# A change to a kernel

A Trainium2 kernel in raw Bass. Each change is traced through the code before it is run; then its result is given, and at the end why.

## The inputs

The reference program's inputs, by name, type and shape:

~~~text
x: float32 [50000, 256]
src: int32 [25000]
dst: int32 [25000]
edge_attr_3: float32 [25000, 3]
L0_gnn_W: float32 [8, 256, 256]
L0_gnn_att_src: float32 [8, 256]
L0_gnn_att_dst: float32 [8, 256]
L0_gnn_bias_gat: float32 [8, 256]
L0_gnn_gate_weights: float32 [8]
L0_gnn_ln_gamma: float32 [256]
L0_gnn_ln_beta: float32 [256]
L0_gnn_Wo: float32 [256, 256]
L0_gnn_bo: float32 [256]
L1_gnn_W1: float32 [3, 128]
L1_gnn_b1: float32 [128]
L1_gnn_W2: float32 [128, 1]
L1_gnn_b2: float32 [1]
L1_gnn_Wc: float32 [256, 256]
L1_gnn_bc: float32 [256]
~~~

## The kernel

This version passes the check below. Parts that the changes do not touch are left out, as marked.

~~~python
from contextlib import ExitStack
import numpy as np
import concourse.bass as bass
from concourse import mybir
FP32 = mybir.dt.float32
FP32R = mybir.dt.float32r
BF16 = mybir.dt.bfloat16
I32 = mybir.dt.int32
ALU = mybir.AluOpType
ACT = mybir.ActivationFunctionType
AX = mybir.AxisListType
P = 128
N = 50000
E = 25000
D = 256
A = D // P
# ... lines 17 to 22 left out
NB = 2 * -(-N // (2 * BLK))
NT = NB * TB
K = 14
C = EP // K
CT = C // P
# ... lines 28 to 31 left out
HUGE = 1.0e30
# ... lines 33 to 35 left out
def pipeline(eng, units, unroll, depth, steps):
    most = max(lag for lag, _ in steps)
    head = unroll * (-(-(most + depth) // unroll))
    whole = units // unroll * unroll
    def peeled(turn):
        for lag, fn in steps:
            g = turn - lag
            if 0 <= g < units:
                fn(g, g % unroll, g // unroll)
    for turn in range(head):
        peeled(turn)
    with eng.Fori(head // unroll, whole // unroll) as j:
        for r in range(unroll):
            for lag, fn in steps:
                fn(j * unroll + (r - lag), (r - lag) % unroll, j + (r - lag) // unroll)
    for turn in range(whole, units + most):
        peeled(turn)
def wait_reuse(eng, sem, count):
    if not isinstance(count, int) or count > 0:
        eng.wait_ge(sem, count)
# ... lines 56 to 61 left out
def build(nc, x, edge_index_cols, edge_dst_cols, edge_next_cols, dst_runs, edge_attr_t,
# ... lines 63 to 73 left out
    with ctx:
        def sb(name, shape, dt=FP32, stack=ctx):
            return stack.enter_context(nc.sbuf_tensor(name, shape, dt))
# ... lines 77 to 80 left out
        bank = [ctx.enter_context(nc.psum_tensor(f"bank{i}", [P, 512], FP32)) for i in range(8)]
# ... lines 82 to 89 left out
        m1_hi = sb("m1_hi", [P, A, D + 2], FP32R)
        m1_lo = sb("m1_lo", [P, A, D + 2], FP32R)
# ... lines 92 to 146 left out
        with ExitStack() as ph:
# ... lines 148 to 180 left out
            with nc.Block() as block:
                @block.gpsimd
                def _(pool):
# ... lines 184 to 203 left out
                    pipeline(pool, EB, SL, SL, [(0, gather)])
                    nc.gpsimd.iota(edge_ids[:, :], pattern=[[P, ET]], base=0, channel_multiplier=1)
                @block.sync
                def _(sp):
                    sp.dma_start(idx_cols[:, :, :], edge_index_cols.rearrange("p (b c) -> p b c", b=EB)).then_inc(s_idx, 16)
                    for to, of in v_loads:
                        sp.dma_start(to, of).then_inc(s_vload, 16)
# ... lines 211 to 223 left out
                    pipeline(sp, EB, SL, SL, [(0, load_attr), (2, store_diff), (4, store_scores)])
# ... lines 225 to 228 left out
                def _(dve):
# ... lines 230 to 234 left out
                    def prepare():
# ... lines 236 to 247 left out
                        link(nc.vector.tensor_scalar(gsh[:, 0:H], gate_bc[:, :], gmax[:, 0:1], None, ALU.subtract))
                        nc.vector.tensor_scalar(gsh[0:SP_ROWS, H:H + 1], gate_rows[0:SP_ROWS, :], gmax[0:SP_ROWS, 0:1], None,
                                                ALU.subtract).then_inc(s_gexp_in, 1)
# ... lines 251 to 263 left out
                    def diff(b, s, q):
                        dve.wait_ge(a_rows[s], 16 * 2 * TB * (q + 1))
                        wait_reuse(dve, a_dps, b - 1)
                        nc.vector.tensor_tensor(df[:, s % 2, :, :], xs[:, s, :, :], xd[:, s, :, :], ALU.subtract
# ... lines 268 to 281 left out
                    pipeline(dve, EB, SL, SL, [(0, diff), (2, evacuate)])
                @block.tensor
                def _(pe):
# ... lines 285 to 317 left out
                    pipeline(pe, EB, SL, SL, [(0, turn), (1, score)])
                @block.scalar
                def _(act):
                    for to, of in mlp_loads:
                        act.dma_start(to, of).then_inc(s_mlpload, 16)
# ... lines 323 to 325 left out
                    def evacuate(b, s, q):
# ... lines 327 to 329 left out
                        nc.scalar.activation(d_t[:, s, 0, :], bank[0][:, :], ACT.Copy)
                        nc.scalar.activation(d_t[:, s, 1, :], bank[1][:, :], ACT.Copy).then_inc(a_dsb, 1)
                        act.wait_ge(a_xps, b + 1)
                        nc.scalar.activation(x_t[:, s, 0, :], bank[2][:, :], ACT.Copy)
                        nc.scalar.activation(x_t[:, s, 1, :], bank[3][:, :], ACT.Copy).then_inc(a_xsb, 1)
# ... lines 335 to 337 left out
                    pipeline(act, EB, 2, 2, [(0, evacuate)])
# ... lines 339 to 374 left out
        with s_ph as ph:
# ... lines 376 to 420 left out
            with nc.Block() as block:
                @block.sync
                def _(sp):
# ... lines 424 to 427 left out
                    for to, of in w_loads:
                        sp.dma_start(to, of).then_inc(s_wts, 16)
# ... lines 430 to 446 left out
                def _(pool):
# ... lines 448 to 478 left out
                    link(nc.gpsimd.tensor_tensor(bc_rest[:, :], bc_one[:, :], bc_16[:, 0, :], ALU.subtract))
                    link(nc.gpsimd.tensor_copy(bc_16[:, 1, :], bc_rest[:, :]))
                    link(nc.gpsimd.tensor_tensor(bc_rest[:, :], bc_rest[:, :], bc_16[:, 1, :], ALU.subtract))
                    nc.gpsimd.tensor_copy(bc_16[:, 2, :], bc_rest[:, :]).then_inc(s_bc, 1)
                    pool.wait_ge(s_mean_sb, 1)
                    for a in range(A):
                        link(nc.gpsimd.tensor_tensor(cwo[:, a, :], wg[:, a, :], means[:, 0, :], ALU.subtract))
                    link(nc.gpsimd.tensor_tensor(out_bias[:, :], bo_row[:, :], means[:, 1, :], ALU.add))
                    pool.wait_ge(s_hi, 1)
                    link(nc.gpsimd.tensor_tensor(w_lo[:, :, :], w_sb[:, :, :], w_hi[:, :, :].bitcast(FP32), ALU.subtract))
                @block.scalar
                def _(act):
                    act.wait_ge(s_pen, 1)
                    nc.scalar.activation(pen_p[0:RP, :], same_p[0:RP, :], ACT.Identity, scale=HUGE, bias=huge_col[0:RP, 0:1]).then_inc(s_pen, 1)
                    nc.scalar.activation(pen_n[0:RP, :], same_n[0:RP, :], ACT.Identity, scale=HUGE, bias=huge_col[0:RP, 0:1]).then_inc(s_pen, 1)
                    nc.scalar.activation(same_bf[:, :], same_p[0:K, :], ACT.Copy).then_inc(s_same_in, 1)
                    act.wait_ge(s_pre_load, 16)
                    nc.scalar.activation(wpre[:, :], wpre[:, :], ACT.Exp, scale=-1.0).then_inc(s_wexp, 1)
                    nc.scalar.activation(w_hi[:, :, :], w_sb[:, :, :], ACT.Copy).then_inc(s_hi, 1)
                    act.wait_ge(s_wot, 2 * A)
                    for a in range(A):
                        last = nc.scalar.activation(wot[:, a, :], bank[6 + a][:, 0:D], ACT.Copy)
# ... lines 501 to 506 left out
                    for i in range(2):
                        last = nc.scalar.activation(means[:, i, :], bank[6 + i][:, 0:D], ACT.Copy)
# ... lines 509 to 512 left out
                def _(dve):
# ... lines 514 to 519 left out
                    def run_scan(to, keep, data, flag, op, back):
                        v = (lambda t: t[0:RP, ::-1]) if back else (lambda t: t[0:RP, :])
                        op1 = ALU.max if op == ALU.add else ALU.add
                        first = -HUGE if op == ALU.add else 0.0
                        link(nc.vector.tensor_tensor_scan(v(to), v(keep), v(data), first, op, op1))
                        link(nc.vector.tensor_copy(carry[0:RP, :], to[0:RP, 0:1] if back else to[0:RP, C - 1:C]))
# ... lines 526 to 534 left out
                        nc.vector.tensor_tensor_scan(chain[:, o], rows[:, wf], rows[:, w], first, op, op1).then_inc(s_carry_in, 1)
                        dve.wait_ge(s_carry, scans[0])
                        link(nc.vector.tensor_copy(carry[0:RP, :], bank[1][0:RP, 0:1]))
                        link(nc.vector.tensor_tensor_scan(v(to), v(keep), v(data), carry[0:RP, 0:1], op, op1))
# ... lines 539 to 553 left out
                    nc.vector.tensor_tensor(run1[0:RP, :], s_edge[0:RP, :], run2[0:RP, :], ALU.subtract).then_inc(s_exp_in, 1)
                    nc.vector.tensor_tensor(work[0:RP, :], s_self[0:RP, :], run2[0:RP, :], ALU.subtract).then_inc(s_exp_in, 1)
# ... lines 556 to 559 left out
                    link(nc.vector.tensor_tensor(work[0:RP, :], run1[0:RP, :], work[0:RP, :], ALU.subtract))
# ... lines 561 to 565 left out
                    for n, (j, m) in enumerate(GRP):
                        dve.wait_ge(s_cols, n + 1)
                        src = bank[2 + n % 2][:, :].rearrange("p (j r) -> p j r", r=P)
                        to = beta_cols_sb[:, :, :].rearrange("p h (k j) -> p j (h k)", j=CT)
                        nc.vector.tensor_copy(to[:, j:j + m, :], src[:, 0:m, 0:RP])
                        src = bank[4 + n % 2][:, :].rearrange("p (j r) -> p j r", r=P)
                        to = deg_inv[:, :].rearrange("p (k j) -> p j k", j=CT)
                        last = nc.vector.tensor_copy(to[:, j:j + m, :], src[:, 0:m, SP_ROWS:RP])
# ... lines 574 to 580 left out
                def _(pe):
# ... lines 582 to 586 left out
                    for n, back in enumerate((False, True, False, True)):
# ... lines 588 to 591 left out
                        at = 2 if back else 0
                        nc.tensor.matmul(bank[1][0:RP, 0:1], chain[0:1, at:at + RP], one[0:1, 0:1], start=True, stop=True
# ... lines 594 to 636 left out
        with ExitStack() as ph:
# ... lines 638 to 648 left out
            with nc.Block() as block:
                @block.sync
                def _(sp):
# ... lines 652 to 663 left out
                    pipeline(sp, EB, 2, 2, [(0, load), (1, load_mask), (4, store)])
# ... lines 665 to 667 left out
                def _(pool):
                    nc.gpsimd.memset(grow[:, :, :, D:ROW], 0.0).then_inc(b_pad, 1)
                    nc.gpsimd.memset(pfx[:, 1, :, BLK - 1:BLK], 0.0).then_inc(b_pad, 1)
                    def split(b, s, q):
                        hold(pool, b_hi, b + 1, pool_gate)
                        hold(pool, b_u, TB * NQ * (b - 1), pool_gate)
                        nc.gpsimd.tensor_tensor(lo[:, s, :, :], dt[:, s, :, :], hi[:, s, :, :].bitcast(FP32), ALU.subtract
# ... lines 675 to 685 left out
                    def finish(b, s, q):
# ... lines 687 to 694 left out
                    pipeline(pool, EB, 2, 2, [(0, split), (1, note_last), (4, finish)])
# ... lines 696 to 698 left out
                def _(act):
                    def split(b, s, q):
                        act.wait_ge(b_load[s], 16 * (q + 1))
                        wait_reuse(act, b_u, TB * NQ * (b - 1))
                        nc.scalar.activation(hi[:, s, :, :], dt[:, s, :, :], ACT.Copy).then_inc(b_hi, 1)
                    def init(b, s, q):
                        for t in range(TB):
                            act.wait_ge(b_u, TB * NQ * b + NQ * t + 1)
                            wait_reuse(act, b_sum, TB * b + t - 1)
                            for h in range(2):
                                last = nc.scalar.activation(acc[:, t % 2, h, :], bank[0][:, h * D:(h + 1) * D], ACT.Copy,
                                                            scale=beta_cols_sb[:, h, bass.ds(b * TB + t, 1)])
                            last.then_inc(b_init, 1)
                    def evacuate(b, s, q):
# ... lines 713 to 715 left out
                        for half in range(2):
                            last = nc.scalar.activation(grow[:, s, 2 * half:2 * half + 2, 0:D],
                                                        bank[6 + half][:, :].rearrange("p (t d) -> p t d", d=D), ACT.Copy)
                        last.then_inc(b_evac, 1)
                    pipeline(act, EB, 2, 2, [(0, split), (1, init), (3, evacuate)])
                @block.vector
                def _(dve):
# ... lines 723 to 756 left out
                    def link(ins):
                        done[0] += 1
                        ins.then_inc(b_prep, 1)
                        dve.wait_ge(b_prep, done[0])
                    link(nc.vector.memset(m1[:, :, D:D + 2], 0.0))
                    link(nc.vector.reduce_sum(wsum[:, 0:A], m1[:, :, 0:D], AX.X))
                    link(nc.vector.reduce_sum(wsum[:, A:A + 1], bgat[:, 0:D], AX.X))
                    link(nc.vector.tensor_scalar(m1[:, :, D], wsum[:, 0:A], -1.0 / D, None, ALU.mult))
                    nc.vector.tensor_scalar(bgat[:, D:D + 1], wsum[:, A:A + 1], -1.0 / D, None, ALU.mult).then_inc(b_bmean, 1)
                    for w, w_up, w_rest in ((m1, m1_hi, m1_lo), (cwo, cwo_hi, cwo_lo)):
                        link(nc.vector.tensor_copy(w_up[:, :, :], w[:, :, :]))
                        link(nc.vector.tensor_tensor(w_rest[:, :, :], w[:, :, :], w_up[:, :, :].bitcast(FP32), ALU.subtract))
                    dve.wait_ge(b_pad, 2)
                    pipeline(dve, EB, 2, 2, [(4, means), (1, accumulate), (2, scan)])
                @block.tensor
                def _(pe):
                    def products(b, s, q):
                        pe.wait_ge(b_hi, b + 1)
                        pe.wait_ge(b_lo, b + 1)
                        for t in range(TB):
                            u = TB * b + t
                            e = slice(t * P, (t + 1) * P)
                            for n in range(NQ):
                                w = slice(2 * n * D, 2 * (n + 1) * D)
                                if n == 0:
                                    wait_reuse(pe, b_init, u)
                                else:
                                    wait_reuse(pe, b_acc, 6 * (u - 1) + 2 * n)
                                for a in range(A):
                                    nc.tensor.matmul(bank[n][:, :], hi[:, s, a, e], w_hi[:, a, w], start=a == 0, stop=False)
                                    nc.tensor.matmul(bank[n][:, :], hi[:, s, a, e], w_lo[:, a, w], start=False, stop=False)
                                    last = nc.tensor.matmul(bank[n][:, :], lo[:, s, a, e], w_hi[:, a, w], start=False,
                                                            stop=a == A - 1)
                                last.then_inc(b_u, 1)
                    def transpose(b, s, q):
                        pe.wait_ge(b_sum, TB * (b + 1))
                        wait_reuse(pe, b_scan, b)
                        for t in range(TB):
                            for a in range(A):
                                last = nc.tensor.transpose(bank[4 + a][:, t * P:(t + 1) * P],
                                                           gsum[:, s, t, a * P:(a + 1) * P], ident[:, :])
                        last.then_inc(b_gt, 1)
                    def back(b, s, q):
                        pe.wait_ge(b_scan, b + 1)
                        wait_reuse(pe, b_evac, b)
                        for t in range(TB):
                            for a in range(A):
                                at = (t % 2) * D + a * P
                                last = nc.tensor.transpose(bank[6 + t // 2][:, at:at + P],
                                                           pfx[:, s, a, t * P:(t + 1) * P], ident[:, :])
                        last.then_inc(b_back, 1)
                    pipeline(pe, EB, 2, 2, [(1, products), (2, transpose), (3, back)])
        c_x = [sem(f"c_x{s}") for s in range(SL)]
        c_last = sem("c_last")
        c_last_rest = sem("c_last_rest")
        c_lidx = sem("c_lidx")
        c_fill = sem("c_fill")
        c_tmpl = sem("c_tmpl")
        c_rows = [sem(f"c_rows{s}") for s in range(SL)]
        c_xb = sem("c_xb")
        c_dinv = sem("c_dinv")
        c_xt = sem("c_xt")
        c_xt_hi = sem("c_xt_hi")
        c_xt_lo = sem("c_xt_lo")
        c_res = sem("c_res")
        c_res_sb = sem("c_res_sb")
        c_var = sem("c_var")
        c_rt = sem("c_rt")
        c_rt_hi = sem("c_rt_hi")
        c_rt_lo = sem("c_rt_lo")
        c_o = sem("c_o")
        c_std = sem("c_std")
        c_rstd = sem("c_rstd")
        c_y = sem("c_y")
        c_mv2 = sem("c_mv2")
        c_agg2 = sem("c_agg2")
        c_std2 = sem("c_std2")
        c_rstd2 = sem("c_rstd2")
        c_shift = sem("c_shift")
        c_fin = sem("c_fin")
# ... lines 837 to 848 stand in the diff
        def blocks(eng, depth, steps):
            most = max(lag for lag, _ in steps)
            head = SL * (-(-(most + depth) // SL))
            whole = NB // SL * SL
            assert whole < NB
            def peeled(turn):
                for lag, fn in steps:
                    g = turn - lag
                    if 0 <= g < NB:
                        fn(g, g % SL, g // SL, g == NB - 1)
            for turn in range(head):
                peeled(turn)
            with eng.Fori(head // SL, whole // SL) as j:
                for r in range(SL):
                    for lag, fn in steps:
                        fn(j * SL + (r - lag), (r - lag) % SL, j + (r - lag) // SL, False)
            for turn in range(whole, NB + most):
                peeled(turn)
        with ExitStack() as ph:
            xin = sb("xin", [P, SL, TB, D], stack=ph)
            xb = sb("xb", [P, SL, TB, D], stack=ph)
            lidx = sb("lidx", [P, SL, TB], I32, stack=ph)
            fill = sb("fill", [P, TB, ROW], stack=ph)
            gin = sb("gin", [P, SL, TB, ROW], stack=ph)
            xt_hi = sb("xt_hi", [P, 4, A, P], FP32R, stack=ph)
            xt_lo = sb("xt_lo", [P, 4, A, P], FP32R, stack=ph)
            res = sb("res", [P, 4, D + 1], stack=ph)
            squares = sb("squares", [P, 2, D], stack=ph)
            ssq = sb("ssq", [P, SL, TB], stack=ph)
            rt_hi = sb("rt_hi", [P, RT, A, P], FP32R, stack=ph)
            rt_lo = sb("rt_lo", [P, RT, A, P], FP32R, stack=ph)
            y = sb("y", [P, SL, TB, D], stack=ph)
            xo = sb("xo", [P, SL, TB, ROW], stack=ph)
            st2 = sb("st2", [P, 4, 6], stack=ph)
            mv2 = sb("mv2", [P, SL, TB, 2], stack=ph)
            rstd = sb("rstd", [P, SL, TB], stack=ph)
            rstd2 = sb("rstd2", [P, SL, TB], stack=ph)
            shift = sb("shift", [P, SL, TB], stack=ph)
            with nc.Block() as block:
                @block.sync
                def _(sp):
                    def load(b, s, q, last):
                        hold(sp, c_xb, b + 1 - SL, sp_gate)
                        hold(sp, c_xt, TB * (b + 1 - SL), sp_gate)
                        sp.dma_start(xin[:, s, :, :], node_rows(x, b, D, last)).then_inc(c_x[s], 16)
                        if isinstance(b, int) and b == 0:
                            for b0, b1, done in ((0, SL, c_last), (SL, NB - 1, c_last_rest)):
                                sp.dma_start(last_sb[:, b0:b1, :], last_of[b0 * BLK:b1 * BLK, :]
                                             .rearrange("(b p t) o -> p b (t o)", p=P, t=TB)).then_inc(done, 16)
                            sp.dma_start(last_sb[:, NB - 1, :], last_of[LAST_BASE:N, :].rearrange("(p t) o -> p (t o)", p=P)
                                         ).then_inc(c_last_rest, 16)
                    def store(b, s, q, last):
                        hold(sp, c_fin, TB * (b + 1), sp_gate)
                        hold(sp, c_dinv, b + 1, sp_gate)
                        if last:
                            hold(sp, c_out[s - 1], 16 * (q + 1), sp_gate)
                        sp.dma_start(node_rows(x1_tab, b, ROW, last), xo[:, s, :, :]).then_inc(c_out[s], 16)
                    blocks(sp, SL, [(0, load), (OUT_BEHIND, store)])
                    for s in range(SL):
                        hold(sp, c_out[s], 16 * len(range(s, NB, SL)), sp_gate)
                @block.gpsimd
                def _(pool):
                    nc.gpsimd.memset(xo[:, :, :, D:ROW], 0.0).then_inc(c_tmpl, 1)
                    nc.gpsimd.memset(fill[:, :, D:ROW], 0.0).then_inc(c_tmpl, 1)
                    hold(pool, c_tmpl, 2, pool_gate)
                    nc.gpsimd.memset(fill[:, :, D + 1:D + 2], 1.0).then_inc(c_tmpl, 1)
                    nc.gpsimd.tensor_copy(fill[:, :, 0:D + 1], bgat[:, :].unsqueeze(1).to_broadcast([P, TB, D + 1])).then_inc(c_tmpl, 1)
                    hold(pool, c_tmpl, 4, pool_gate)
                    def gather(b, s, q, last):
                        hold(pool, c_fill, b + 1, pool_gate)
                        if isinstance(b, int):
                            pool.wait_ge(c_last, 16)
                            if b >= SL:
                                pool.wait_ge(c_last_rest, 32)
                        hold(pool, c_rows[s], 16 * TB * q, pool_gate)
                        nc.gpsimd.tensor_copy(lidx[:, s, :], last_sb[:, bass.ds(b, 1), :].rearrange("p o t -> p (o t)")
                                              ).then_inc(c_lidx, 1)
                        hold(pool, c_lidx, b + 1, pool_gate)
                        for t in range(TB):
                            nc.gpsimd.indirect_dma_start(
                                out=gin[:, s, t, :], out_offset=None, in_=gat_tab[:, :],
                                in_offset=bass.IndirectOffsetOnAxis(ap=lidx[:, s, t:t + 1], axis=0),
                                bounds_check=EP - 1, oob_is_err=False).then_inc(c_rows[s], 16)
                    def residual(b, s, q, last):
                        hold(pool, c_x[s], 16 * (q + 1), pool_gate)
                        hold(pool, c_y, TB * (b + 1 - SL), pool_gate)
                        nc.gpsimd.tensor_tensor(xb[:, s, :, :], xin[:, s, :, :],
                                                out_bias[:, :].unsqueeze(1).to_broadcast([P, TB, D]), ALU.add).then_inc(c_xb, 1)
                    def factor(b, s, q, last):
                        hold(pool, c_rows[s], 16 * TB * (q + 1), pool_gate)
                        hold(pool, c_out[s], 16 * q, pool_gate)
                        nc.gpsimd.tensor_copy(xo[:, s, :, D:D + 1], gin[:, s, :, D + 1:D + 2]).then_inc(c_dinv, 1)
                    blocks(pool, SL, [(3, factor), (0, gather), (2, residual)])
                @block.tensor
                def _(pe):
# ... lines 944 to 952 stand in the diff
                        pe.wait_ge(c_xt_hi, g + 1)
                        pe.wait_ge(c_xt_lo, g + 1)
                        wait_reuse(pe, c_res_sb, g - 1)
                        for a in range(A):
                            to = bank[2 + r % 2][:, 0:D + 2]
                            nc.tensor.matmul(to, xt_hi[:, r % 4, a, :], m1_hi[:, a, :], start=a == 0, stop=False)
                            nc.tensor.matmul(to, xt_hi[:, r % 4, a, :], m1_lo[:, a, :], start=False, stop=False)
                            last = nc.tensor.matmul(to, xt_lo[:, r % 4, a, :], m1_hi[:, a, :], start=False, stop=a == A - 1)
# ... lines 961 to 969 stand in the diff
                        pe.wait_ge(c_rt_hi, g + 1)
                        pe.wait_ge(c_rt_lo, g + 1)
                        wait_reuse(pe, c_y, g - 1)
                        for a in range(A):
                            to = bank[6 + r % 2][:, 0:D]
                            nc.tensor.matmul(to, rt_hi[:, r % RT, a, :], cwo_hi[:, a, :], start=a == 0, stop=False)
                            nc.tensor.matmul(to, rt_hi[:, r % RT, a, :], cwo_lo[:, a, :], start=False, stop=False)
                            last = nc.tensor.matmul(to, rt_lo[:, r % RT, a, :], cwo_hi[:, a, :], start=False, stop=a == A - 1)
                        last.then_inc(c_o, 1)
                    pipeline(pe, NT, U, 2, [(0, x_transpose), (RES_LAG, residual), (RT_LAG, res_transpose), (OUT_LAG, project)])
                @block.scalar
                def _(act):
                    def refill(s):
                        nc.scalar.activation(gin[:, s, :, :], fill[:, :, :], ACT.Copy).then_inc(c_fill, 1)
                    def refill_used(g, r, q):
                        if r % TB == TB - 1:
                            s = r // TB
                            act.wait_ge(c_res_sb, g + 1)
                            act.wait_ge(c_dinv, SL * q + s + 1)
                            refill(s)
                    act.wait_ge(c_tmpl, 4)
                    for s in range(SL):
                        refill(s)
# ... lines 993 to 1004 stand in the diff
                        wait_reuse(act, c_var, g - 1)
                        nc.scalar.activation(squares[:, r % 2, :], res[:, r % 4, 0:D], ACT.Square, bias=res[:, r % 4, D:D + 1],
                                             accum_out=ssq[:, r // TB, r % TB:r % TB + 1]).then_inc(c_var, 1)
                    def std(g, r, q):
                        if r % TB == TB - 1:
                            s = r // TB
                            act.wait_ge(c_var, g + 1)
                            wait_reuse(act, c_y, g + 1 - U)
                            nc.scalar.activation(rstd[:, s, :], ssq[:, s, :], ACT.Sqrt, scale=1.0 / D, bias=eps_col[:, 0:1]
                                                 ).then_inc(c_std, 1)
                    def std2(g, r, q):
                        if r % TB == TB - 1:
                            s = r // TB
                            act.wait_ge(c_agg2, g + 1)
                            nc.scalar.activation(rstd2[:, s, :], mv2[:, s, :, 1], ACT.Sqrt, bias=eps_col[:, 0:1]).then_inc(c_std2, 1)
                    def finish(g, r, q):
                        s, t = r // TB, r % TB
                        if t == 0:
                            act.wait_ge(c_shift, SL * q + s + 1)
# ... lines 1024 to 1036 stand in the diff
                        dve.wait_ge(c_res, g + 1)
                        if t == 0:
                            dve.wait_ge(c_rows[s], 16 * TB * (q + 1))
                        wait_reuse(dve, c_rt, g - 3)
                        wait_reuse(dve, c_var, g - 3)
                        nc.vector.tensor_tensor(res[:, r % 4, :], gin[:, s, t, 0:D + 1], bank[2 + r % 2][:, 0:D + 1], ALU.add
# ... lines 1043 to 1049 stand in the diff
                            s = r // TB
                            dve.wait_ge(c_std, SL * q + s + 1)
                            nc.vector.reciprocal(rstd[:, s, :], rstd[:, s, :]).then_inc(c_rstd, 1)
                    def add_residual(g, r, q):
                        s, t = r // TB, r % TB
                        dve.wait_ge(c_o, g + 1)
                        if t == 0:
                            dve.wait_ge(c_rstd, SL * q + s + 1)
                            dve.wait_ge(c_xb, SL * q + s + 1)
                            wait_reuse(dve, c_fin, g + TB - U)
                        nc.vector.scalar_tensor_tensor(y[:, s, t, :], bank[6 + r % 2][:, 0:D], rstd[:, s, t:t + 1],
                                                       xb[:, s, t, :], ALU.mult, ALU.add).then_inc(c_y, 1)
                    def stats2(g, r, q):
                        dve.wait_ge(c_y, g + 1)
                        nc.vector.bn_stats(st2[:, r % 4, :], y[:, r // TB, r % TB, :]).then_inc(c_mv2, 1)
                    def aggregate2(g, r, q):
                        hold(dve, c_mv2, g + 1, dve_gate)
                        if r % TB == 0:
                            hold(dve, c_shift, SL * (q - 1) + r // TB + 1, dve_gate)
                        nc.vector.bn_aggr(mv2[:, r // TB, r % TB, :], st2[:, r % 4, :]).then_inc(c_agg2, 1)
                    def scale2(g, r, q):
                        if r % TB == TB - 1:
                            s = r // TB
                            dve.wait_ge(c_std2, SL * q + s + 1)
                            nc.vector.reciprocal(rstd2[:, s, :], rstd2[:, s, :]).then_inc(c_rstd2, 1)
                    def shifts2(g, r, q):
                        if r % TB == TB - 1:
                            s = r // TB
# ... lines 1078 to 1086 stand in the diff
        d_scaled = sem("d_scaled")
        d_t_ps = sem("d_t_ps")
        d_scan = sem("d_scan")
        d_back = sem("d_back")
        d_evac = sem("d_evac")
        d_fac = sem("d_fac")
        d_pad = sem("d_pad")
        d_out = [sem(f"d_out{s}") for s in range(2)]
        d_mask = [sem(f"d_mask{s}") for s in range(SL)]
        with ExitStack() as ph:
            mask = sb("mask_d", [P, SL, BLK], BF16, stack=ph)
            idx = sb("idx_d", [P, SL, TB], I32, stack=ph)
            xr = sb("xr", [P, SL, TB, ROW], stack=ph)
            coef = sb("coef", [P, 2, TB], stack=ph)
            scaled = sb("scaled", [P, 2, TB, D], stack=ph)
            pfx = sb("pfx_d", [P, 2, A, BLK], stack=ph)
            trow = sb("trow", [P, 2, TB, ROW], stack=ph)
            with nc.Block() as block:
                @block.gpsimd
                def _(pool):
                    def gather(b, s, q):
                        hold(pool, d_scaled, TB * (b + 1 - SL), pool_gate)
                        nc.gpsimd.tensor_copy(idx[:, s, :], idx_cols[:, bass.ds(b, 1), 0:TB].rearrange("p o c -> p (o c)")
                                              ).then_inc(d_idx, 1)
                        hold(pool, d_idx, b + 1, pool_gate)
                        for t in range(TB):
                            nc.gpsimd.indirect_dma_start(
                                out=xr[:, s, t, :], out_offset=None, in_=x1_tab[:, :],
                                in_offset=bass.IndirectOffsetOnAxis(ap=idx[:, s, t:t + 1], axis=0),
                                bounds_check=N - 1, oob_is_err=False).then_inc(d_rows[s], 16)
                    pipeline(pool, EB, SL, SL, [(0, gather)])
                @block.vector
                def _(dve):
                    def coefficient(b, s, q):
                        dve.wait_ge(d_rows[s], 16 * TB * (q + 1))
                        wait_reuse(dve, d_scaled, TB * (b - 1))
                        nc.vector.tensor_tensor(coef[:, s % 2, :], beta_cols_sb[:, H, bass.ds(b * TB, TB)], xr[:, s, :, D], ALU.mult
                                                ).then_inc(d_coef, 1)
                    def scan(b, s, q):
                        dve.wait_ge(d_mask[s], 16 * (q + 1))
                        dve.wait_ge(d_t_ps, b + 1)
                        wait_reuse(dve, d_back, b - 1)
                        wait_reuse(dve, d_scan, b)
                        for a in range(A):
                            last = nc.vector.tensor_tensor_scan(
                                pfx[:, s % 2, a, :], mask[:, s, :], bank[a][:, :],
                                pfx[:, 1 - s % 2, a, BLK - 1:BLK], ALU.mult, ALU.add)
                        last.then_inc(d_scan, 1)
                    def factor(b, s, q):
                        wait_reuse(dve, d_out[s % 2], 16 * (2 * q + s // 2))
                        nc.vector.tensor_copy(trow[:, s % 2, :, D:D + 1], deg_inv[:, bass.ds(b * TB, TB)].unsqueeze(2)
                                              ).then_inc(d_fac, 1)
                    nc.vector.memset(trow[:, :, :, D:ROW], 0.0).then_inc(d_pad, 1)
                    nc.vector.memset(pfx[:, 1, :, BLK - 1:BLK], 0.0).then_inc(d_pad, 1)
                    dve.wait_ge(d_pad, 2)
                    pipeline(dve, EB, SL, SL, [(0, coefficient), (1, scan), (2, factor)])
                @block.scalar
                def _(act):
                    def scale(b, s, q):
                        act.wait_ge(d_coef, b + 1)
                        wait_reuse(act, d_t_ps, b - 1)
                        for t in range(TB):
                            nc.scalar.activation(scaled[:, s % 2, t, :], xr[:, s, t, 0:D], ACT.Copy, scale=coef[:, s % 2, t:t + 1]
                                                 ).then_inc(d_scaled, 1)
                    def evacuate(b, s, q):
                        act.wait_ge(d_back, b + 1)
                        wait_reuse(act, d_out[s % 2], 16 * (2 * q + s // 2))
                        for half in range(2):
                            last = nc.scalar.activation(trow[:, s % 2, 2 * half:2 * half + 2, 0:D],
                                                        bank[2 + half][:, :].rearrange("p (t d) -> p t d", d=D), ACT.Copy)
                        last.then_inc(d_evac, 1)
                    pipeline(act, EB, SL, SL, [(0, scale), (2, evacuate)])
                @block.tensor
                def _(pe):
                    def transpose(b, s, q):
                        pe.wait_ge(d_scaled, TB * (b + 1))
                        wait_reuse(pe, d_scan, b)
                        for t in range(TB):
                            for a in range(A):
                                last = nc.tensor.transpose(bank[a][:, t * P:(t + 1) * P],
                                                           scaled[:, s, t, a * P:(a + 1) * P], ident[:, :])
                        last.then_inc(d_t_ps, 1)
                    def back(b, s, q):
                        pe.wait_ge(d_scan, b + 1)
                        wait_reuse(pe, d_evac, b)
                        for t in range(TB):
                            for a in range(A):
                                at = (t % 2) * D + a * P
                                last = nc.tensor.transpose(bank[2 + t // 2][:, at:at + P],
                                                           pfx[:, s, a, t * P:(t + 1) * P], ident[:, :])
                        last.then_inc(d_back, 1)
                    pipeline(pe, EB, 2, 2, [(0, transpose), (1, back)])
                @block.sync
                def _(sp):
# ... lines 1181 to 1189 left out
                    pipeline(sp, EB, SL, SL, [(0, load_mask), (3, store)])
# ... lines 1191 to 1209 left out
        with ExitStack() as ph:
# ... lines 1211 to 1222 left out
            with nc.Block() as block:
# ... lines 1224 to 1254 left out
                def _(pe):
                    def transpose(g, r, q):
                        pe.wait_ge(e_mix, g + 1)
                        wait_reuse(pe, e_rt_sb, g - 1)
                        for a in range(A):
                            last = nc.tensor.transpose(bank[r % 2][:, a * P:(a + 1) * P], mix[:, r % 4, a * P:(a + 1) * P],
                                                       ident[:, :])
                        last.then_inc(e_rt, 1)
# ... lines 1263 to 1269 left out
                    pipeline(pe, NT, U, 2, [(0, transpose), (2, project)])
                @block.scalar
                def _(act):
                    def refill(s):
                        nc.scalar.activation(gin[:, s, :, :], fill[:, :, :], ACT.Copy).then_inc(e_fill, 1)
                    def refill_used(g, r, q):
# ... lines 1276 to 1281 left out
                    def evacuate(g, r, q):
                        act.wait_ge(e_rt, g + 1)
                        wait_reuse(act, e_o, g - 3)
                        nc.scalar.activation(rt[:, r % 4, :, :], bank[r % 2][:, 0:D].rearrange("p (a e) -> p a e", a=A), ACT.Copy
                                             ).then_inc(e_rt_sb, 1)
                    def std(g, r, q):
# ... lines 1288 to 1291 left out
                    def finish(g, r, q):
# ... lines 1293 to 1296 left out
                        nc.scalar.activation(xo[:, s, t, :], y[:, s, t, :], ACT.Identity, bias=shift[:, s, t:t + 1],
                                             scale=rstd[:, s, t:t + 1]).then_inc(e_fin, 1)
                    pipeline(act, NT, U, U, [(0, evacuate), (7, std), (1, refill_used), (13, finish)])
                @block.vector
                def _(dve):
# ... lines 1302 to 1309 left out
                    def add_residual(g, r, q):
                        s, t = r // TB, r % TB
                        dve.wait_ge(e_o, g + 1)
                        if t == 0:
                            wait_reuse(dve, e_fin, g + TB - U)
# ... lines 1315 to 1323 left out
                    def scale(g, r, q):
# ... lines 1325 to 1334 left out
                    pipeline(dve, NT, U, U, [(0, mix_rows), (4, add_residual), (5, stats), (6, aggregate), (8, scale), (9, shifts)])
# ... lines 1336 to 1368 left out
~~~

## The check

Each version is built for the chip and then run in the instruction-level simulator with its race detector on. The run must end, and the outputs must be finite and agree with the reference within bounds. A version can fail by a data race, a semaphore race, a deadlock, NaN or inf, wrong values, a read of memory that it has not written, or a refusal by the build. The simulator fills memory that was never written with NaN and refuses most reads of bytes that still belong to an earlier tile. The race detector takes semaphore waits and drains, with what follows from them, as order. Queue order serves between TensorE's matmuls and transposes, except in the row-tile case below; on another engine it does not order a compute instruction's write after an earlier compute instruction's read, whatever the distance. It also counts as data races, when nothing orders them, two engines on one PSUM bank and 32-partition quadrant, reads included; two matmuls from different row tiles of one tiling mode into one bank and quadrant; and two Pool instructions in which different Q7 cores both read or both write the same 16 partitions, the cores being counted from each operand's start partition. A wait on an engine's compute instruction covers its earlier compute instructions. Most reads of SBUF or PSUM bytes last written under another tensor's name are refused, padding included.

## Change 1, to the kernel above

~~~diff
--- before.py
+++ after.py
@@ -837,12 +837,15 @@
         c_out = [sem(f"c_out{s}") for s in range(SL)]
         U = SL * TB
         RT = 8
-        RES_LAG = 3
-        RT_LAG = 5
-        OUT_LAG = 11
-        FIN_LAG = 20
+        RES_LAG = 4
+        RT_LAG = 7
+        OUT_LAG = 12
+        FIN_LAG = 22
         OUT_BEHIND = 7
         last_sb = sb("last_sb", [P, NB, TB], I32)
+        def half_bank(first, r):
+            at = r % 2 * D
+            return bank[first + r // 2 % 2][:, at:at + D]
         def node_rows(table, b, width, last):
             base = LAST_BASE if last else b * BLK
             return table[bass.ds(base, BLK), 0:width].rearrange("(p t) c -> p t c", p=P)
@@ -944,9 +947,9 @@
                     def x_transpose(g, r, q):
                         if r % TB == 0:
                             pe.wait_ge(c_x[r // TB], 16 * (q + 1))
-                        wait_reuse(pe, c_xt_lo, g - 1)
+                        wait_reuse(pe, c_xt_lo, g - 3)
                         for a in range(A):
-                            last = nc.tensor.transpose(bank[r % 2][:, a * P:(a + 1) * P],
+                            last = nc.tensor.transpose(half_bank(0, r)[:, a * P:(a + 1) * P],
                                                        xin[:, r // TB, r % TB, a * P:(a + 1) * P], ident[:, :])
                         last.then_inc(c_xt, 1)
                     def residual(g, r, q):
@@ -961,9 +964,9 @@
                         last.then_inc(c_res, 1)
                     def res_transpose(g, r, q):
                         pe.wait_ge(c_res_sb, g + 1)
-                        wait_reuse(pe, c_rt_lo, g - 1)
+                        wait_reuse(pe, c_rt_lo, g - 3)
                         for a in range(A):
-                            last = nc.tensor.transpose(bank[4 + r % 2][:, a * P:(a + 1) * P],
+                            last = nc.tensor.transpose(half_bank(4, r)[:, a * P:(a + 1) * P],
                                                        res[:, r % 4, a * P:(a + 1) * P], ident[:, :])
                         last.then_inc(c_rt, 1)
                     def project(g, r, q):
@@ -993,12 +996,12 @@
                     def x_evacuate(g, r, q):
                         act.wait_ge(c_xt, g + 1)
                         wait_reuse(act, c_res, g - 3)
-                        nc.scalar.activation(xt_hi[:, r % 4, :, :], bank[r % 2][:, 0:D].rearrange("p (a e) -> p a e", a=A),
+                        nc.scalar.activation(xt_hi[:, r % 4, :, :], half_bank(0, r).rearrange("p (a e) -> p a e", a=A),
                                              ACT.Copy).then_inc(c_xt_hi, 1)
                     def res_evacuate(g, r, q):
                         act.wait_ge(c_rt, g + 1)
                         wait_reuse(act, c_o, g + 1 - RT)
-                        nc.scalar.activation(rt_hi[:, r % RT, :, :], bank[4 + r % 2][:, 0:D].rearrange("p (a e) -> p a e", a=A),
+                        nc.scalar.activation(rt_hi[:, r % RT, :, :], half_bank(4, r).rearrange("p (a e) -> p a e", a=A),
                                              ACT.Copy).then_inc(c_rt_hi, 1)
                     def variance(g, r, q):
                         act.wait_ge(c_res_sb, g + 1)
@@ -1024,13 +1027,14 @@
                             wait_reuse(act, c_out[s], 16 * q)
                         nc.scalar.activation(xo[:, s, t, 0:D], y[:, s, t, :], ACT.Identity, bias=shift[:, s, t:t + 1],
                                              scale=rstd2[:, s, t:t + 1]).then_inc(c_fin, 1)
-                    pipeline(act, NT, U, U, [(0, x_evacuate), (RT_LAG, res_evacuate), (RES_LAG + 1, variance), (RT_LAG + 1, std), (OUT_LAG + 3, std2),
-                                             (RT_LAG + 3, refill_used), (FIN_LAG, finish)])
+                    pipeline(act, NT, U, U, [(1, x_evacuate), (RT_LAG + 1, res_evacuate), (RES_LAG + 2, variance),
+                                             (RES_LAG + 4, std), (OUT_LAG + 4, std2), (RES_LAG + 4, refill_used),
+                                             (FIN_LAG, finish)])
                 @block.vector
                 def _(dve):
                     def x_low(g, r, q):
                         dve.wait_ge(c_xt_hi, g + 1)
-                        nc.vector.tensor_tensor(xt_lo[:, r % 4, :, :], bank[r % 2][:, 0:D].rearrange("p (a e) -> p a e", a=A),
+                        nc.vector.tensor_tensor(xt_lo[:, r % 4, :, :], half_bank(0, r).rearrange("p (a e) -> p a e", a=A),
                                                 xt_hi[:, r % 4, :, :].bitcast(FP32), ALU.subtract).then_inc(c_xt_lo, 1)
                     def add_rows(g, r, q):
                         s, t = r // TB, r % TB
@@ -1043,7 +1047,7 @@
                                                 ).then_inc(c_res_sb, 1)
                     def res_low(g, r, q):
                         dve.wait_ge(c_rt_hi, g + 1)
-                        nc.vector.tensor_tensor(rt_lo[:, r % RT, :, :], bank[4 + r % 2][:, 0:D].rearrange("p (a e) -> p a e", a=A),
+                        nc.vector.tensor_tensor(rt_lo[:, r % RT, :, :], half_bank(4, r).rearrange("p (a e) -> p a e", a=A),
                                                 rt_hi[:, r % RT, :, :].bitcast(FP32), ALU.subtract).then_inc(c_rt_lo, 1)
                     def scale(g, r, q):
                         if r % TB == TB - 1:
@@ -1078,9 +1082,9 @@
                             dve.wait_ge(c_rstd2, SL * q + s + 1)
                             nc.vector.scalar_tensor_tensor(shift[:, s, :], mv2[:, s, :, 0], -1.0, rstd2[:, s, :],
                                                            ALU.mult, ALU.mult).then_inc(c_shift, 1)
-                    pipeline(dve, NT, U, U, [(1, x_low), (RES_LAG, add_rows), (OUT_LAG, add_residual),
-                                             (RT_LAG + 1, res_low), (OUT_LAG + 1, stats2), (OUT_LAG + 2, aggregate2),
-                                             (RES_LAG + 4, scale), (OUT_LAG + 4, scale2), (OUT_LAG + 5, shifts2)])
+                    pipeline(dve, NT, U, U, [(2, x_low), (RES_LAG + 1, add_rows), (RT_LAG + 2, res_low),
+                                             (OUT_LAG + 1, add_residual), (OUT_LAG + 2, stats2), (OUT_LAG + 3, aggregate2),
+                                             (RES_LAG + 5, scale), (OUT_LAG + 5, scale2), (OUT_LAG + 6, shifts2)])
         d_idx = sem("d_idx")
         d_rows = [sem(f"d_rows{s}") for s in range(SL)]
         d_coef = sem("d_coef")
~~~

### Trace

**Step 1. The hunks in order.**
- Constants: RES_LAG 3→4, RT_LAG 5→7, OUT_LAG 11→12, FIN_LAG 20→22. New `half_bank(first, r)` returns 256 FP32 columns of `bank[first + r // 2 % 2]`, starting at `r % 2 * D`.
- `x_transpose`: the wait on `c_xt_lo` goes from g-1 to g-3, and the output moves to half of bank 0 or 1.
- `res_transpose`: the wait on `c_rt_lo` goes from g-1 to g-3, and the output moves to half of bank 4 or 5.
- `x_evacuate`, `res_evacuate` (ACT): sources move to the halves. The ACT step list gets new lags.
- `x_low`, `res_low` (DVE): sources move to the halves. The DVE step list gets new lags and a new order.

**Step 2. Addresses of `half_bank`.** With D = 256 each half is 1024 bytes of a 2 KiB bank.
- r=0: bank 0, columns 0:256.
- r=1: bank 0, columns 256:512.
- r=2: bank 1, columns 0:256.
- r=3: bank 1, columns 256:512.
- r=4: bank 0, columns 0:256 again.

In the transposes `[:, a * P:(a + 1) * P]` of the slice gives 0:128 and 128:256 inside the half. The rearrangement with a=2 fits 256 columns. Shapes and bounds hold. With first=4 the banks are 4 and 5. `residual` keeps 2 and 3, and `project` keeps 6 and 7, so no group of steps enters another group's banks.

**Step 3. Is the same half overwritten too early?** Tile g reuses the half of tile g-4. `wait_reuse(pe, c_xt_lo, g - 3)` needs g-3 completions of `x_low`, which are tiles 0 to g-4. For g=4 the count is 1, which is `x_low(0)`. That instruction waited on `c_xt_hi` ≥ 1, so `x_evacuate(0)` is finished too. Byte by byte, reuse is ordered. The same arithmetic closes `res_transpose` with `c_rt_lo`.

**Step 4. Are the bits a problem?** The Trainium skill's page on PSUM says that transposes packed in one bank are harmless to each other because nothing accumulates. Clearing the bank's bits leaves the neighbour's data in place. No wrong value comes from there.

**Step 5. Does another engine use the bank while TensorE writes its other half?** First trips:
- PE turn 0: `x_transpose(0)` waits `c_x[0]` ≥ 16, writes bank 0 columns 0:256, and `c_xt` becomes 1.
- PE turn 1: `x_transpose(1)` has `wait_reuse(pe, c_xt_lo, -2)`, which emits nothing, and r=1 has no `c_x` wait. It writes bank 0 columns 256:512, all 128 partitions.
- ACT turn 1: `x_evacuate(0)` does `act.wait_ge(c_xt, 1)` and has no reuse wait (count -3). It reads bank 0 columns 0:256, all 128 partitions.

The ACT read can start when `c_xt` is 1, and the PE goes on to tile 1 at once. For order, either PE must wait on tile 0's evacuation before turn 1, or ACT must wait for `c_xt` ≥ 2. ACT's preceding wait in this block is `c_tmpl` ≥ 4, before its initial refills, and it concerns the Pool templates. It does not imply tile 1's transpose. PE's next steps, `residual(0)` and so on, come at turn 4. So bank 0 is written by TensorE and read by ScalarE with nothing between them, in all four quadrants. The PSUM page states that disjoint columns of the bank still collide.

**Step 6. A middle trip.** In g=17 (r=1), PE waits `c_xt_lo` ≥ 14, covering tiles 0 to 13. Tile 16 shares bank 0 and is read by `x_evacuate(16)` under `c_xt` ≥ 17, and by `x_low(16)` under `c_xt_hi` ≥ 17. Neither read is ordered against `x_transpose(17)`. For even r, g=18 uses bank 1, whose other half holds tile 15. The wait `c_xt_lo` ≥ 15 covers tile 14 only. Does something else cover `x_low(15)`? PE turn 17 ran `residual(13)`, whose waits reach `c_xt_lo` ≥ 14, and `res_transpose(10)`, which waits `c_res_sb` ≥ 11. That is `add_rows(10)` in DVE turn 15, after `x_low(13)`. Tile 15 stays uncovered as well. The last odd tile behaves like tile 17.

**Step 7. Was the old form free of this?** There, tile g was in `bank[r % 2]` and the wait g-1 covered tile g-2, the only earlier user of that bank still possible. Tile g-1 was in the other bank. The separation that did this is now gone.

**Step 8. Banks 4 and 5.** `res_transpose(1)` waits `c_res_sb` ≥ 2 and nothing on `c_rt_lo`. `res_evacuate(0)` waits `c_rt` ≥ 1. Could `c_res_sb` bring order? `add_rows(1)` is in DVE turn 6, while `res_low(0)` is in turn 9, so it does not. The second conflict has the same form.

**Step 9. Could a deadlock come before it?** Turns by lag:
- `x_evacuate(g)` at ACT g+1, `x_low(g)` at DVE g+2, `residual(g)` at PE g+4, `add_rows(g)` at DVE g+5.
- `res_transpose(g)` at PE g+7, `res_evacuate(g)` at ACT g+8, `res_low(g)` at DVE g+9, `project(g)` at PE g+12, `add_residual(g)` at DVE g+13.
- `project(g)` waits `c_y` ≥ g-1, which is `add_residual(g-2)` at DVE g+11. This turn's `res_low(g+2)` needs ACT turn g+10 and PE turn g+9, both earlier.
- `std` for the block ending at g+3 is in ACT turn g+11 (RES_LAG + 4 = 8), `scale` in DVE turn g+12, and `add_residual(g)` needs it in turn g+13.
- `aggregate2` g+15, `std2` g+16, `scale2` g+17, `shifts2` g+18. `finish(g)` waits the shift of g+3 at DVE g+21, and itself stands at ACT g+22.

Every wait points to an earlier turn, so no cycle shows.

**Step 10. Rings under the new lags.** `xt_hi` and `xt_lo` have 4 slots. `x_evacuate(g)` waits `c_res` ≥ g-3, covering `residual(g-4)`, and `x_low` inherits this through `c_xt_hi`. `res` has 4 slots, and `add_rows` waits both `c_rt` and `c_var` at g-3. `rt_hi` has 8 slots, guarded by `c_o` ≥ g-7. These waits follow distance in slots, not lag, so the data in SBUF stays right.

**Step 11. Weighing.** The build meets no illegal operand, values would be sound, and no deadlock appears. What remains is the unordered pair of `x_transpose(1)` and `x_evacuate(0)` on bank 0 in the first turns, repeated through the loop and again in banks 4 and 5. The detector counts two engines on one bank and quadrant as a race even at disjoint columns. The forecast is a data race by PSUM bank conflict, first between TensorE and ScalarE in bank 0.

Verdict before the run: it fails with a data race (chance of passing: 4 in 100).

### Result

The version failed with a data race.

~~~text
PsumBankConflict: PSUM bank conflict (core 0): Activation READ(bank0) and the earlier PE WRITE(bank0) both use PSUM bank 0, partitions 0-31, and nothing orders them: the earlier instruction is PE instruction #6618 and engine Activation is only synchronized with PE instructions through #6616.
Prior Instruction I-5585 :  PE Matmult out=[dt.float32@bank0_set+384:[[512, 128], [1, 128]]] in=[dt.float32@ident_set:[[128, 128], [1, 128]], dt.float32@xin_set+384:[[4096, 128], [1, 128]]] start_tensor_calc=True stop_tensor_calc=True is_transpose=True tile_size=(128, 128) tile_position=(0, 0)  update:S[c_xt]++1
Current Instruction I-6650 : ACT Activation wait:S[c_xt]>=1 out=[dt.float32r@xt_hi_set:[[1024, 128], [1, 256]]] in=[dt.float32@bank0_set:[[512, 128], [1, 256]], 0, 1, 0] func=ActivationFunctionType.Copy  update:S[c_xt_hi]++1
~~~

## Trying a fix

Step 5 found it: I-5585 is tile 1's transpose (bank0+384), I-6650 tile 0's evacuation, waiting only `c_xt` ≥ 1. Also `x_low(0)` and `x_evacuate(1)` share bank 0 unordered. Each pair needs bank turns: both transposes, both ScalarE reads, both VectorE reads; banks 4 and 5 likewise.

~~~diff
--- before.py
+++ after.py
@@ -948,5 +948,5 @@
                         if r % TB == 0:
                             pe.wait_ge(c_x[r // TB], 16 * (q + 1))
-                        wait_reuse(pe, c_xt_lo, g - 3)
+                        wait_reuse(pe, c_xt_lo, g - 2 - r % 2)
                         for a in range(A):
                             last = nc.tensor.transpose(half_bank(0, r)[:, a * P:(a + 1) * P],
@@ -965,5 +965,5 @@
                     def res_transpose(g, r, q):
                         pe.wait_ge(c_res_sb, g + 1)
-                        wait_reuse(pe, c_rt_lo, g - 3)
+                        wait_reuse(pe, c_rt_lo, g - 2 - r % 2)
                         for a in range(A):
                             last = nc.tensor.transpose(half_bank(4, r)[:, a * P:(a + 1) * P],
@@ -995,10 +995,10 @@
                         refill(s)
                     def x_evacuate(g, r, q):
-                        act.wait_ge(c_xt, g + 1)
+                        act.wait_ge(c_xt, g + 2 - r % 2)
                         wait_reuse(act, c_res, g - 3)
                         nc.scalar.activation(xt_hi[:, r % 4, :, :], half_bank(0, r).rearrange("p (a e) -> p a e", a=A),
                                              ACT.Copy).then_inc(c_xt_hi, 1)
                     def res_evacuate(g, r, q):
-                        act.wait_ge(c_rt, g + 1)
+                        act.wait_ge(c_rt, g + 2 - r % 2)
                         wait_reuse(act, c_o, g + 1 - RT)
                         nc.scalar.activation(rt_hi[:, r % RT, :, :], half_bank(4, r).rearrange("p (a e) -> p a e", a=A),
@@ -1034,5 +1034,5 @@
                 def _(dve):
                     def x_low(g, r, q):
-                        dve.wait_ge(c_xt_hi, g + 1)
+                        dve.wait_ge(c_xt_hi, g + 2 - r % 2)
                         nc.vector.tensor_tensor(xt_lo[:, r % 4, :, :], half_bank(0, r).rearrange("p (a e) -> p a e", a=A),
                                                 xt_hi[:, r % 4, :, :].bitcast(FP32), ALU.subtract).then_inc(c_xt_lo, 1)
@@ -1047,5 +1047,5 @@
                                                 ).then_inc(c_res_sb, 1)
                     def res_low(g, r, q):
-                        dve.wait_ge(c_rt_hi, g + 1)
+                        dve.wait_ge(c_rt_hi, g + 2 - r % 2)
                         nc.vector.tensor_tensor(rt_lo[:, r % RT, :, :], half_bank(4, r).rearrange("p (a e) -> p a e", a=A),
                                                 rt_hi[:, r % RT, :, :].bitcast(FP32), ALU.subtract).then_inc(c_rt_lo, 1)
~~~

An even tile now waits for its odd partner at both readers, and the next pair's first write waits for both `x_low` or `res_low` reads, so one engine at a time holds the bank. The new risk is deadlock. In turn T, TensorE needs VectorE up to T-1, ScalarE needs TensorE up to T, and VectorE needs ScalarE up to T: no cycle. `NT` is even, so no partner is missing. Left-out lines and a hidden second fault remain possible. Chance of passing: 88 in 100.

The patched version passed the check.

The run met no race or deadlock, and its outputs agree with the reference within bounds; it was not run on a chip. The patch cures the fault, and keeps half banks, lags and rings. It gives up evacuating an even tile before its partner is transposed. The forecast's "the next pair's first write" holds only for the next pair in that bank, two pairs on. No run tested the banks 4 and 5 lines alone.

## Why change 1 failed

The deciding rule is the check's, and the Trainium skill's PSUM page has it too: two engines on one bank and quadrant must be ordered, reads included, even at disjoint columns. The kernel before the change was protected by `bank[r % 2]` with the wait at g-1: tile g-1 lay in the other bank, and tile g-2 was already drained. A chip would be harmed when the accesses overlap: the page gives `PSUM_COLLISION` and mostly wrong data for the reader.

The trace in hindsight. Step 5 decided it. Step 6's counts hold (`c_xt_lo` ≥ 14 at g=17, ≥ 15 at g=18), as do the turns of step 8 (6 against 9) and of step 9. The trace did not name the overlap of the two readers, `x_low(0)` and `x_evacuate(1)`, in one bank. The failing run settles only the TensorE and ScalarE pair in bank 0. The conflict in banks 4 and 5 (step 8) follows from the code but was not shown by a run; the patched version orders it with the same waits. The passing run bears out steps 9 and 10 for the patched version, whose lags and rings are those of the change, not for the failing one by itself.

To carry over. When a change packs two tiles into one PSUM bank on the same 32-partition quadrants, check that every reader of one half is ordered against the TensorE write of the other half, and against any other engine's read of the other half. Reuse waits counted per half protect the bytes, not the bank.
